# A change to a kernel

A Trainium2 kernel in raw Bass. Each change is traced through the code before it is run; then its result is given, and at the end why.

## The inputs

From the reference program:

~~~python
kernel_name = 'mk_adaln_d1_jaxref_r8_f7d8bc'
~~~

The reference program's inputs, by name, type and shape:

~~~text
L0_attn_x: float32 [16, 512, 128]
L0_attn_Win: float32 [128, 256]
L0_attn_bin_: float32 [256]
L0_attn_Bp: float32 [256, 16]
L0_attn_Cp: float32 [16, 256]
L0_attn_Dp: float32 [256]
L0_attn_Wout: float32 [256, 128]
L0_attn_bout: float32 [128]
L0_ffn_Wr: float32 [128, 8]
L0_ffn_br: float32 [8]
L0_ffn_W1: float32 [8, 128, 512]
L0_ffn_b1: float32 [8, 512]
L0_ffn_g1: float32 [8, 512]
L0_ffn_be1: float32 [8, 512]
L0_ffn_W2: float32 [8, 512, 128]
L0_ffn_b2: float32 [8, 128]
L0_ffn_g2: float32 [8, 128]
L0_ffn_be2: float32 [8, 128]
L0_c: float32 [16, 128]
L0_wmod: float32 [128, 768]
~~~

## The kernel

This version passes the check below. Parts that the changes do not touch are left out, as marked.

~~~python
from contextlib import ExitStack
import concourse.bass as bass
from concourse import mybir
def adaln_ssm_moe_kernel(nc, x_in, win_in, bin_in, bp_in, cp_in, dp_in, wout_in, bout_in, wr_in, br_in,
                         w1_in, b1_in, g1_in, be1_in, w2_in, b2_in, g2_in, be2_in, c_in, wmod_in, out):
    F32, F32R, BF16 = mybir.dt.float32, mybir.dt.float32r, mybir.dt.bfloat16
    I32, U32 = mybir.dt.int32, mybir.dt.uint32
    ALU = mybir.AluOpType
    ACT = mybir.ActivationFunctionType
    AX = mybir.AxisListType.X
    B, L, D = x_in.shape
    P = 128
    J = L // P
    T = B * L
    NT = T // P
    DI, NS = bp_in.shape
    CI = DI // P
    E, _, F = w1_in.shape
    CF = F // P
    TOPK = 2
    EPS = 1e-5
    DECAY = 0.9
    REGION = T + P
# ... lines 24 to 30 stand in the diff
    ROUND1 = (ROUND1_BATCHES * J * TOPK * P - E * (P - 1)) // P
    ROUND2 = EXPERT_TILES - ROUND1
    assert ROUND1 % 8 == 0 and GROUP_ENDS[-1] == B and max(ROUND1, ROUND2) <= P
    assert D == P and B % 8 == 0 and E * CF == 4 * J * TOPK
    x_v = x_in.rearrange("b l d -> (b l) d").rearrange("(n p) d -> p n d", p=P)
    out_v = out.rearrange("b l d -> (b l) d").rearrange("(n p) d -> p n d", p=P)
    rows_d = nc.dram_tensor("expert_rows", (SPARE + NSPARE * P, ROW), F32, kind="Internal").ap()
    results_d = nc.dram_tensor("expert_results", (TOPK * T, D), F32, kind="Internal").ap()
    results_v = results_d.rearrange("(n p k) d -> p n (k d)", p=P, k=TOPK)
# ... lines 40 to 42 left out
    with ExitStack() as ctx:
        def sb(name, shape, dt=F32):
            return ctx.enter_context(nc.sbuf_tensor(name, shape, dt))
        def sem(name):
            return ctx.enter_context(nc.semaphore(name))
        bank = [ctx.enter_context(nc.psum_tensor(f"bank{n}", [P, 512], F32)) for n in range(8)]
        X = sb("X", [P, NT, D])
        W1hi = sb("W1hi", [P, E, F], F32R)
        W1lo = sb("W1lo", [P, E, F], F32R)
        W2 = sb("W2", [P, E * CF, D])
        SLOTS = 8
        shifts = sb("shifts", [P, SLOTS, 3 * D])
        shifts_flat = shifts[:].rearrange("p n d -> p (n d)")
        gb_rows = sb("gb_rows", [P, B, D])
        win = sb("win", [P, DI])
# ... lines 58 to 64 stand in the diff
        dcol = sb("dcol", [P, CI])
        boutc = sb("boutc", [P, 1])
# ... lines 67 to 72 left out
        RESULTS = 8
# ... lines 74 to 92 left out
        b1hi = sb("b1hi", [E, F], F32R)
        b1_parts = sb("b1_parts", [P, E, F], F32R)
# ... lines 95 to 101 stand in the diff
        eps = sb("eps", [P, 1])
        root_of_eps = sb("root_of_eps", [P, 1])
# ... lines 104 to 107 left out
        token = sb("token", [P, NT])
        padding = sb("padding", [P, ROW])
# ... lines 110 to 126 left out
        nm = [sb(f"nm_{q}", [P, 2 * J]) for q in range(2)]
        ve12, sq12, hv12, rs12, nm12 = [sb(f"{name}_12", [P, 2, J]) for name in ("ve", "sq", "hv", "rs", "nm")]
# ... lines 129 to 135 stand in the diff
        besti = [sb(f"besti_{q}", [P, J, 8], U32) for q in range(2)]
        hot = [sb(f"hot_{q}", [P, J, TOPK, E]) for q in range(2)]
        hots = [sb(f"hots_{q}", [P, J + 1, E], BF16) for q in range(2)]
        region = sb("region", [P, E], BF16)
        placed = [sb(f"placed_{q}", [P, J, TOPK, E]) for q in range(2)]
        slot = [sb(f"slot_{k}", [P, J, TOPK], I32) for k in range(RING)]
        GROUPS = len(GROUP_ENDS)
        EE = GROUPS * E
        cnt = sb("cnt", [P, EE])
        cnt_i = sb("cnt_i", [P, GROUPS, E], I32)
# ... lines 146 to 152 stand in the diff
        W1E = 2
        w1_raw = [shifts_flat[:, q * W1E * F:(q + 1) * W1E * F].rearrange("p (e f) -> p e f", e=W1E) for q in range(2)]
# ... lines 155 to 158 left out
        past = sb("past", [P, EE])
        hop = sb("hop", [P, EE])
        full = sb("full", [P, E + EE])
        own_turn = sb("own_turn", [P, 1])
        spread = sb("spread", [P, 2, P])
        tile_e = sb("tile_e", [P, EXPERT_TILES])
        experts = sb("experts", [P, EXPERT_TILES], I32)
        tile_row = sb("tile_row", [P, EXPERT_TILES], I32)
        hrow = [sb(f"hrow_{n}", [P, ROW])[:] for n in range(SLOTS)]
# ... lines 168 to 179 left out
        VS = 8
        vs = [wmod[:, (2 + n) * D:(3 + n) * D] for n in range(4)] + [sb(f"vs_{n}", [P, D])[:] for n in range(4, VS)]
        second_gains = [t[0:E, :] for t in vs[VS - 2:]]
# ... lines 183 to 189 stand in the diff
        EARLY = EXPERT_TILES // 8 + 1 - EARLY_TURN
        FIRST_COMBINED = 50
        GB_PARTS = 4
# ... lines 193 to 198 stand in the diff
            return FIRST_COMBINED + 2 * (b * J + j)
        def pieces_at(i):
            return [(b, j) for b in range(EARLY) for j in range(J) if piece_tile(b, j) == i]
        assert all(tiles_for(b) + 11 <= piece_tile(b, 0) for b in range(EARLY))
# ... lines 203 to 207 left out
        shift_rows += [of[:, n * 3 * D:(n + 1) * 3 * D] for of in (xi_flat[1], mix_flat) for n in range(2)]
# ... lines 209 to 213 left out
        def pair_uses(i):
            return sum(pair(m) == pair(i) for m in range(min(i // 2 * 2 + 2, EXPERT_TILES)))
# ... lines 216 to 220 left out
        def last_user(i):
            return max((m for m in range(i) if ring(m) == ring(i)), default=None)
# ... lines 223 to 236 left out
        small_loaded = sem("small_loaded")
# ... lines 238 to 249 left out
        (n1_ready, t1_done, h1T_ready, xi0_done, xi1_done, xi0_ready, xi1_ready, z_done,
# ... lines 251 to 260 stand in the diff
        newton = [[sem(f"{what}{n}_ready") for what in ("sq", "hv", "rs")] for n in range(2)]
        cube_ready = sem("cube_ready")
        stats_ready, first_stats_ready, first_mv_ready = sem("stats_ready"), sem("first_stats_ready"), sem("first_mv_ready")
        rows_stored = [sem(f"rows_stored{k}") for k in range(RING)]
        sums_done, sums_copied, sums_stored, sums_loaded, w2_ready = (
            sem("sums_done"), sem("sums_copied"), sem("sums_stored"), sem("sums_loaded"), sem("w2_ready"))
        count_done, counts_ready, table_step, spread_ready, spread_done, table_ready, padding_stored = (
            sem("count_done"), sem("counts_ready"), sem("table_step"), sem("spread_ready"), sem("spread_done"),
            sem("table_ready"), sem("padding_stored"))
        hrow_loaded = [sem(f"hrow_loaded{n}") for n in range(SLOTS)]
        (t3_done, h3hi_ready, h3lo_ready, h_done, r_ready, tr_done, rT_ready, y_done, stf_ready, v0_ready, v_ready, sty_ready,
         vg_ready, vs_ready, y_ready, target_ready) = [sem(n) for n in (
# ... lines 273 to 275 left out
        results_stored = [sem(f"pair_of_results_stored{n}") for n in range(RESULTS)]
# ... lines 277 to 281 left out
        lead_ready, half_gate_ready, gates_ready, last_y_ready = sem("lead_ready"), sem("half_gate_ready"), sem("gates_ready"), sem("last_y_ready")
# ... lines 283 to 287 left out
        def on(i, n):
            return not isinstance(i, int) or 0 <= i < n
# ... lines 290 to 311 left out
        def tiles(b):
            return bass.ds(b * J, J)
        @block.sync
        def _(sp):
# ... lines 316 to 319 left out
            sp.dma_start(win[:], win_in).then_inc(small_loaded, 16)
            sp.dma_start(wout[:], wout_in.rearrange("(c p) d -> p c d", p=P)).then_inc(small_loaded, 16)
            sp.dma_start(bp[:], bp_in.rearrange("(c p) s -> p c s", p=P)).then_inc(small_loaded, 16)
            sp.dma_start(cp[:], cp_in).then_inc(small_loaded, 16)
# ... lines 324 to 330 stand in the diff
            sp.dma_start(be1r[:], be1_in.rearrange("e (c p) -> (e c) p", p=P)).then_inc(gains_loaded, 16)
# ... lines 332 to 357 left out
            sp.dma_start(means[:, 0:E, :], sums_d[1:2].broadcast_to([P, E, D])).then_inc(sums_loaded, 16)
# ... lines 359 to 361 left out
            sp.dma_start(b1_parts[0:1, :, :].bitcast(F32), b1hi[:].bitcast(F32)).then_inc(b1_stored, 16)
            sp.dma_start(b1_parts[1:2, :, :].bitcast(F32), b1lo[:].bitcast(F32)).then_inc(b1_stored, 16)
            sp.wait_ge(dve_setup, SETUP_PADDING)
            for n in range(NSPARE):
                sp.dma_start(rows_d[SPARE + n * P:SPARE + (n + 1) * P, :], padding[:]).then_inc(spare_stored, 16)
# ... lines 367 to 375 left out
            row_of, expert_of = {}, {}
# ... lines 377 to 390 left out
            for k in range(RING):
                sp.wait_ge(rows_stored[k], stored(ROUND1_BATCHES, k))
            def load_rows(i, n):
                sp.dma_start(hrow[n], rows_d[bass.ds(row_of[i], P), :]).then_inc(hrow_loaded[n], 16)
            SHIFT_LAG = SLOTS // 2
            def load_shifts(i):
                if i % AT_ONCE == 0:
# ... lines 398 to 405 stand in the diff
                    load_row_numbers(i)
                sp.wait_ge(t3_done, i + 1 - SLOTS)
                sp.wait_ge(target_ready, i + 1 - SLOTS)
# ... lines 409 to 415 left out
            def store_padding(e):
# ... lines 417 to 422 left out
                sp.dma_start(rows_d[bass.ds(count_of[e] + e * REGION, P), :], padding[:]).then_inc(padding_stored, 16)
# ... lines 424 to 431 left out
            for k in range(RING):
                sp.wait_ge(rows_stored[k], stored(B, k))
            def results_of(tiles_stored):
                for n in range(RESULTS):
                    last = max(i for i in range(tiles_stored) if pair(i) == n)
                    sp.wait_ge(results_stored[n], 16 * pair_uses(last))
            def load_early(b):
# ... lines 439 to 442 left out
                sp.dma_start(early01[b % 2], results_v[:, tiles(b), :]).then_inc(early_loaded[b % 2], 16)
            def store_early(b):
                sp.wait_ge(early_out_ready, (b + 1) * J)
                sp.dma_start(out_v[:, tiles(b), :], X[:, tiles(b), :]).then_inc(out_stored, 16)
# ... lines 447 to 467 left out
            def load_late(b):
                results_of(tiles_for(b))
                sp.dma_start(late01[b], results_v[:, tiles(b), :]).then_inc(late_loaded[b], 16)
# ... lines 471 to 482 left out
            def store_late(b):
                sp.wait_ge(late_out_ready, b - EARLY + 1)
                sp.dma_start(out_v[:, tiles(b), :], X[:, tiles(b), :]).then_inc(out_stored, 16)
# ... lines 486 to 498 left out
        def _(pool):
            nc.gpsimd.iota(offs[:], pattern=[[1, P]], base=0, channel_multiplier=-1).then_inc(pool_consts, 1)
            nc.gpsimd.iota(iota_ei[:], pattern=[[1, E]], base=0, channel_multiplier=0).then_inc(pool_consts, 1)
            nc.gpsimd.iota(token_i[:], pattern=[[TOPK * P, NT]], base=0, channel_multiplier=TOPK).then_inc(pool_consts, 1)
# ... lines 503 to 506 left out
            for n in range(E // W1E):
# ... lines 508 to 514 left out
                for m in range(PIECES):
                    cut = slice(m * width, (m + 1) * width)
                    pool.wait_ge(w1hi_ready, n * PIECES + m + 1)
                    ins = nc.gpsimd.tensor_tensor(W1lo[:, part, cut], w1_raw[n % 2][:, :, cut], W1hi[:, part, cut], ALU.subtract)
                ins.then_inc(w1lo_ready, 1)
            def rows_of(b):
                pool.wait_ge(rows_ready, b + 1)
                pool.wait_ge(ids_ready, b + 1)
                pool.wait_ge(slot_ready, b + 1)
                pool.nop(nofuse=True)
# ... lines 525 to 564 stand in the diff
                    pool.wait_ge(gb_loaded, 16 * GB_PARTS)
# ... lines 566 to 568 left out
                                        ALU.mult).then_inc(early_gb_ready, 1)
            def early_out_of(b, j):
# ... lines 571 to 584 stand in the diff
                for b, j in pieces_at(i - 1):
# ... lines 586 to 594 stand in the diff
                early_gb_of(EARLY - 1, j)
            for j in range(J):
                early_out_of(EARLY - 1, j)
        @block.scalar
        def _(act):
            act.wait_ge(c_loaded, 16)
# ... lines 601 to 607 stand in the diff
                act.wait_ge(dve_setup, SETUP_PADDING)
                nc.scalar.activation(b1hi[:], b1f[:], ACT.Copy).then_inc(act_setup, 1)
                nc.scalar.activation(onesr[:], onesf[:], ACT.Copy).then_inc(act_setup, 1)
# ... lines 611 to 616 left out
            def mixer_step(s, q, e, k):
# ... lines 618 to 622 left out
                if on(s - 2, B):
                    act.wait_ge(t2_done, s - 1)
                    nc.scalar.activation(h2T[q][:], bank[6][:], ACT.Identity, bias=mod[:, 3, bass.ds(s - 2, 1)],
                                         scale=mod[:, 4, bass.ds(s - 2, 1)]).then_inc(h2T_ready, 1)
# ... lines 627 to 641 left out
                if on(s - 2, B):
                    act.wait_ge(back_done, s - 1)
# ... lines 644 to 651 stand in the diff
                                         scale=mod[:, 2, bass.ds(s, 1)]).then_inc(mix_ready, 1)
                if on(s - 1, B):
                    normalise(s - 1, n2[1 - q], 0, rs[q], nm[q], range(J // 2, J)).then_inc(n2_ready, 1)
# ... lines 655 to 676 left out
            def transposed_r(s, q):
                act.wait_ge(tr_done, s)
                nc.scalar.activation(rT[1 - q][:], bank[3 * q][:], ACT.Copy).then_inc(rT_ready, 1)
            def expert_step(s, n):
                q = n % 2
                if on(s + 1, EXPERT_TILES):
                    act.wait_ge(t3_done, s + 2)
                    nc.scalar.activation(h3hi[1 - q][:], bank[7 - q][:, 0:P], ACT.Copy).then_inc(h3hi_ready, 1)
# ... lines 685 to 691 left out
                if on(s - 3, EXPERT_TILES):
                    act.wait_ge(v0_ready, s - 2)
                    if on(s - 5, EXPERT_TILES):
                        act.wait_ge(vg_ready, s - 4)
# ... lines 696 to 706 stand in the diff
                    act.wait_ge(mve_ready, s)
# ... lines 708 to 715 left out
            def write_late(b):
                act.wait_ge(late_total_done, b - EARLY + 1)
                nc.scalar.activation(X[:, tiles(b), :], late_total[b], ACT.Copy).then_inc(late_out_ready, 1)
# ... lines 719 to 727 left out
        def _(dve):
            vec = nc.vector
            done = [0]
            def mark(ins):
                ins.then_inc(dve_setup, 1)
                done[0] += 1
            dve.wait_ge(pool_consts, 5)
            vec.tensor_scalar(ident[:], offs[:], 0.0, None, ALU.is_equal)
# ... lines 736 to 738 left out
            vec.tensor_copy(token[:], token_i[:])
            vec.tensor_scalar(own_tile[:], offs[:, 0:1], -1.0, None, ALU.mult)
            vec.memset(begin_row[:, EE:EE + 1], float(SPARE))
            vec.memset(hots[0][:, J, :], 0.0)
# ... lines 743 to 753 stand in the diff
            assert done[0] == SETUP_CT
            def first_mods():
# ... lines 756 to 760 left out
                mark(vec.tensor_scalar(mod[:, 4, :], m[:, 4, :], 1.0, None, ALU.add))
                assert done[0] == SETUP_MOD
# ... lines 763 to 774 left out
            def gains_setup():
                dve.wait_ge(pe_setup, 4)
                vec.tensor_copy(g1T[:], bank[7][:, 0:E * CF])
                vec.tensor_scalar(be1_g1m[:, :, 1], bank[7][:, 0:E * CF], 1.0 / F, None, ALU.mult)
                mark(vec.tensor_copy(be1_g1m[:, :, 0], bank[7][:, E * CF:2 * E * CF]))
                assert done[0] == SETUP_SUMS
                dve.wait_ge(act_setup, 2)
                mark(vec.tensor_tensor(b1lo[:], b1f[:], b1hi[:], ALU.subtract))
                assert done[0] == SETUP_END
# ... lines 784 to 786 left out
            def table_step_done(ins):
# ... lines 788 to 794 stand in the diff
            def own_sums(parts):
                vec.tensor_reduce(own_e[:], past[:, 0:parts], axis=AX, op=ALU.add)
                table_step_done(vec.tensor_reduce(own_hop[:], hop[:, 0:parts], axis=AX, op=ALU.add))
            def own_first_row():
                table_step_done(vec.scalar_tensor_tensor(own_row[:], own_tile[:], float(P), own_hop[:], ALU.mult, ALU.add))
            def spread_out():
                vec.tensor_scalar(spread[:, 0, :], ident[:], own_e[:], None, ALU.mult)
                ins = vec.tensor_scalar(spread[:, 1, :], ident[:], own_row[:], None, ALU.mult)
# ... lines 803 to 832 left out
            def round2_table(n):
# ... lines 834 to 858 left out
                if n == 8:
                    passed(EE)
                if n == 9:
                    own_sums(EE)
                if n == 10:
                    vec.tensor_reduce(own_turn[:], past[:, E - 1:EE - E:E], axis=AX, op=ALU.add)
                    own_first_row()
                if n == 11:
                    vec.tensor_tensor(own_row[:], own_row[:], begin_row[:, 0:1], ALU.add)
                    table_step_done(vec.scalar_tensor_tensor(own_e[:], own_turn[:], -float(E), own_e[:], ALU.mult, ALU.add))
# ... lines 869 to 875 stand in the diff
            def first_stats(b, j):
# ... lines 877 to 910 left out
            def scale_w2(s, m):
                n = (s - W2_FROM) * W2_PIECES + m
                if 0 <= n < E * CF:
                    if n == 0:
                        dve.wait_ge(sums_loaded, 16)
                    ins = vec.scalar_tensor_tensor(W2[:, n:n + 1, :], W2[:, n:n + 1, :], g1T[:, n:n + 1],
# ... lines 917 to 925 left out
            def mixer_step(s, q, e, k):
# ... lines 927 to 931 left out
                k3 = (k - 3) % RING
# ... lines 933 to 940 left out
                    copy_sums(0)
# ... lines 942 to 949 stand in the diff
                round1_table(s, 0)
                if on(c, B):
                    dve.wait_ge(logit_ready, c + 1)
                    dve.nop(nofuse=True)
                    for j in range(J):
                        ins = vec.max(best[:, c * J + j, :], logit[p][:, j, :])
                    ins.then_inc(best_ready, 1)
                scale_w2(s, 1)
                round1_table(s, 1)
                if on(c, B):
                    dve.wait_ge(best_ready, c + 1)
                    dve.nop(nofuse=True)
                    for j in range(J):
                        ins = vec.max_index(besti[p][:, j, :], best[:, c * J + j, :], logit[p][:, j, :])
# ... lines 964 to 966 left out
                if on(c, B):
                    dve.wait_ge(besti_ready, c + 1)
                    vec.tensor_tensor(
                        hot[p][:], iota_e[:].rearrange("p (a b e) -> p a b e", a=1, b=1).broadcast_to([P, J, TOPK, E]),
                        besti[p][:, :, 0:TOPK].rearrange("p j (k o) -> p j k o", o=1).broadcast_to([P, J, TOPK, E]),
# ... lines 972 to 978 stand in the diff
                    xa = X[:, tiles(a), :]
# ... lines 980 to 986 stand in the diff
                    for j in range(J):
# ... lines 988 to 1029 left out
                if any_norm:
# ... lines 1031 to 1033 left out
                    if on(s - 3, B):
                        dve.wait_ge(n2_ready, s - 2)
# ... lines 1036 to 1043 left out
                if on(c, B):
                    dve.wait_ge(rank_done, c + 1)
                    if c in GROUP_ENDS[:-1]:
                        vec.tensor_copy(cnt_i[:, GROUP_ENDS.index(c), :], bank[7][:, COUNTS])
# ... lines 1048 to 1054 stand in the diff
                    first_mv(s + 3)
                refine(0)
# ... lines 1057 to 1061 left out
                if on(c, B):
                    dve.wait_ge(placed_ready, c + 1)
                    with nc.allow_low_precision(reason="one whole number below 2**24 and zeros"):
                        vec.tensor_reduce(slot[k3][:], placed[p][:], axis=AX, op=ALU.add).then_inc(slot_ready, 1)
# ... lines 1066 to 1077 left out
            dve.wait_ge(small_loaded, 16 * 9)
# ... lines 1079 to 1090 left out
            mark(ins)
            assert done[0] == SETUP_MIX
# ... lines 1093 to 1096 left out
            dve.wait_ge(best_ready, B)
            vec.tensor_tensor(lead[:], best[:, :, 0], best[:, :, 1], ALU.subtract).then_inc(lead_ready, 1)
            dve.wait_ge(table_ready, 1)
            def target_of(i, n):
# ... lines 1101 to 1113 stand in the diff
                k3 = ring(s - 3)
# ... lines 1115 to 1117 left out
                vec.scalar_tensor_tensor(wide(v0[p]), wide(bank[4 + p][:, 0:D]), rse[q][:, 0:1],
                                         wide(shift_rows[k3][:, 0:D]), ALU.mult, ALU.add).then_inc(v0_ready, 1)
# ... lines 1120 to 1132 stand in the diff
                dve.nop(nofuse=True)
                vec.bn_stats(sty[q][:], v[q][:]).then_inc(sty_ready, 1)
# ... lines 1135 to 1162 left out
            def expert_step(s, n):
# ... lines 1164 to 1167 left out
                if s == TABLE2_STEPS + 1:
                    dve.wait_ge(spread_done, 2)
# ... lines 1170 to 1203 left out
            def early_sum(b, j):
# ... lines 1205 to 1207 left out
                ins = vec.scalar_tensor_tensor(ysum[b % 2][:, j, :], early01[b % 2][:, j, D:2 * D],
                                               gate[:, 1, b * J + j:b * J + j + 1], y0g[b % 2][:, j, :], ALU.mult, ALU.add)
                ins.then_inc(early_sum_ready, 1)
            def late_sum(b, groups):
                for j in groups:
                    dve.wait_ge(early_y0g_ready, b * J + j + 1)
                    ins = vec.scalar_tensor_tensor(late_sums[b][:, j, :], late01[b][:, j, D:2 * D],
# ... lines 1215 to 1229 left out
            for h in range(2):
# ... lines 1231 to 1234 left out
                vec.tensor_tensor(late_sums[LAST][:, part, :], late_sums[LAST][:, part, :],
                                  gb_rows[:, LAST:B, :].broadcast_to([P, HALF, D]), ALU.mult).then_inc(last_gb_ready, 1)
# ... lines 1237 to 1239 left out
        def _(pe):
            mm, tr = nc.tensor.matmul, nc.tensor.transpose
            pe.wait_ge(dve_setup, SETUP_PADDING)
            pe.wait_ge(act_setup, 1)
            tr(bank[0][:, 0:B], c_act[:], ident[0:B, 0:B]).then_inc(pe_setup, 1)
# ... lines 1245 to 1252 left out
            mm(bank[4][0:B, D:2 * D], cT[:], wmod[:, 5 * D:6 * D], start=True, stop=True).then_inc(pe_setup, 1)
            keep_busy(3)
            pe.wait_ge(small_loaded, 16 * 9)
# ... lines 1256 to 1259 left out
            def gains():
                pe.wait_ge(gains_loaded, 48)
                tr(bank[7][:, 0:E * CF], g1r[:], ident[0:E * CF, 0:E * CF])
                tr(bank[7][:, E * CF:2 * E * CF], be1r[:], ident[0:E * CF, 0:E * CF]).then_inc(pe_setup, 1)
# ... lines 1264 to 1274 left out
            def transpose_batch(to, of):
                for j in range(J):
                    ins = tr(bank[to][:, j * P:(j + 1) * P], of(j), ident[:])
                return ins
            def mixer_step(s, q, e, k):
                p = 1 - q
                if on(s, B):
                    pe.wait_ge(h1T_ready, s + 1)
                    mm(bank[1][:], win[:, 0:P], h1T[q][:], start=True, stop=True).then_inc(xi0_done, 1)
                    mm(bank[2][:], win[:, P:2 * P], h1T[q][:], start=True, stop=True).then_inc(xi1_done, 1)
# ... lines 1285 to 1287 left out
                if on(s - 2, B):
                    pe.wait_ge(n2_ready, s - 1)
                    if on(s - 3, B):
# ... lines 1291 to 1304 stand in the diff
                        mm(acc[:, j + 1:J, :], ones[:], hots[p][:, j:j + 1, :].broadcast_to([P, J - 1 - j, E]),
# ... lines 1306 to 1308 left out
                    mm(acc, ones[:], hots[p][:, J:J + 1, :].broadcast_to([P, J, E]),
# ... lines 1310 to 1312 left out
                if on(s, B):
                    pe.wait_ge(xi0_ready, s + 1)
                    mm(bank[3][:], wz[:, 0, :], xi[q][:, 0, :], start=True, stop=False)
                    pe.wait_ge(xi1_ready, s + 1)
                    mm(bank[3][:], wz[:, 1, :], xi[q][:, 1, :], start=False, stop=False)
                    mm(bank[3][:, 1:L], wv[:, 0, :], xi[q][:, 0, 0:L - 1], start=False, stop=False)
                    mm(bank[3][:, 1:L], wv[:, 1, :], xi[q][:, 1, 0:L - 1], start=False, stop=True).then_inc(z_done, 1)
# ... lines 1320 to 1322 left out
                if on(s - 2, B):
                    pe.wait_ge(h2T_ready, s - 1)
# ... lines 1325 to 1333 stand in the diff
                if on(s - SUMS_FROM, E):
# ... lines 1335 to 1337 left out
            pe.wait_ge(x1_ready, B)
            mm(bank[5][:, 0:E], ones[:], hots[B % 2][:, J, :], start=True, stop=True).then_inc(count_done, 1)
            pe.wait_ge(placed_ready, B)
            pe.wait_ge(rows_ready, B)
# ... lines 1342 to 1346 left out
            def load_expert(i):
                _, values = nc.values_load_multi_w_load_instructions(
                    experts[0:1, i:i + 1], engines=(mybir.EngineType.PE,), min_val=0, max_val=E - 1,
                    skip_runtime_bounds_check_because="a count of experts, cut off at E - 1")
                expert_of[i] = values[0]
            def expert_step(s, n):
                q, p = n % 2, 1 - n % 2
# ... lines 1354 to 1360 stand in the diff
                    pe.wait_ge(h3lo_ready, s + 1)
                    if on(s - 2, EXPERT_TILES):
                        pe.wait_ge(r_ready, s - 1)
                    mm(h, onesr[:], b1_parts[:, bass.ds(e, 1), :], start=True, stop=False)
                    mm(h, h3hi[q][:], W1hi[:, bass.ds(e, 1), :], start=False, stop=False)
                    mm(h, h3hi[q][:], W1lo[:, bass.ds(e, 1), :], start=False, stop=False)
                    mm(h, h3lo[q][:], W1hi[:, bass.ds(e, 1), :], start=False, stop=True).then_inc(h_done, 1)
                if on(s + 1, EXPERT_TILES):
                    load_expert(s + 1)
                if on(s - 1, EXPERT_TILES):
                    pe.wait_ge(r_ready, s)
                    for ch in range(CF):
                        ins = tr(bank[3 * q][:, ch * P:(ch + 1) * P], r[p][:, ch * P:(ch + 1) * P], ident[:])
                    ins.then_inc(tr_done, 1)
                if on(s - 2, EXPERT_TILES):
                    e2 = expert_of[s - 2]
                    acc = bank[4 + q][:, 0:D].rearrange("p (o d) -> p o d", o=1)
                    pe.wait_ge(rT_ready, s - 1)
                    if on(s - 4, EXPERT_TILES):
# ... lines 1380 to 1386 stand in the diff
                    ins.then_inc(y_done, 1)
# ... lines 1388 to 1392 left out
            for b in range(EARLY, LAST):
                mm(late_total[b], ident[:], X[:, tiles(b), :], start=True, stop=False)
            for b in range(EARLY, LAST):
                pe.wait_ge(late_gb_ready, b - EARLY + 1)
                mm(late_total[b], ident[:], late_sums[b], start=False, stop=True).then_inc(late_total_done, 1)
# ... lines 1398 to 1416 left out
~~~

## The check

Each version is built for the chip and then run in the instruction-level simulator with its race detector on. The run must end, and the outputs must be finite and agree with the reference within bounds. A version can fail by a data race, a semaphore race, a deadlock, NaN or inf, wrong values, a read of memory that it has not written, or a refusal by the build. The simulator fills memory that was never written with NaN and refuses most reads of bytes that still belong to an earlier tile.

## Change 1, to the kernel above

~~~diff
--- before.py
+++ after.py
@@ -24,7 +24,10 @@
     EXPERT_TILES = TOPK * NT + E - 1
     SPARE = E * REGION
     NSPARE = EXPERT_TILES - TOPK * NT
-    ROW = D + 2
+    TAGS = 2
+    ROW = TAGS + D
+    TOKEN, EXPERT, H = slice(0, 1), slice(1, 2), slice(TAGS, TAGS + D)
+    LOGITS = slice(TAGS + D, TAGS + D + E)
     NOWHERE = 65536.0
     ROUND1_BATCHES = 4
     GROUP_ENDS = (ROUND1_BATCHES, 7, 10, 13, 14, 15, 16)
@@ -58,7 +61,6 @@
         wout = sb("wout", [P, CI, D])
         wz = sb("wz", [P, CI, D])
         wv = sb("wv", [P, CI, D])
-        wr = sb("wr", [P, E])
         br = sb("br", [P, E])
         wmod = sb("wmod", [P, 6 * D])
         bcol = sb("bcol", [P, CI])
@@ -95,7 +97,9 @@
         onesr = sb("onesr", [P, P], F32R)
         onesf = sb("onesf", [P, P])
         offs = sb("offs", [P, P], I32)
-        ident = sb("ident", [P, P])
+        WIDE = P + E
+        ident_wr = sb("ident_wr", [P, WIDE])
+        ident, wr = ident_wr[:, 0:P], ident_wr[:, P:WIDE]
         before = sb("before", [P, P], BF16)
         ones = sb("ones", [P, P], BF16)
         decay = sb("decay", [P, L])
@@ -129,7 +133,7 @@
         n2 = [sb(f"n2_{q}", [P, J, D]) for q in range(2)]
         h2T = [sb(f"h2T_{q}", [P, L]) for q in range(2)]
         RING = 5
-        rows_ring = sb("rows_ring", [P, RING, J, ROW])
+        rows_ring = sb("rows_ring", [P, RING, J, TAGS + WIDE])
         rows = [rows_ring[:, k, :, :] for k in range(RING)]
         logit = [sb(f"logit_{q}", [P, J, E]) for q in range(2)]
         best = sb("best", [P, NT, 8])
@@ -146,7 +150,6 @@
         nt_i = sb("nt_i", [P, EE], I32)
         nt_f = sb("nt_f", [P, EE])
         ends = sb("ends", [P, EE])
-        ones_e = sb("ones_e", [P, EE])
         jump = sb("jump", [P, EE])
         step_of = sb("step_of", [P, EE])
         begin_row = sb("begin_row", [P, EE + 1])
@@ -183,7 +186,11 @@
         TARGETS = 32
         target = [sb(f"target_{n}", [P, 1], I32) for n in range(TARGETS)]
         gate = sb("gate", [P, TOPK, NT])
-        COUNTS = slice(2 * J * E, 2 * J * E + E)
+        ACC = slice(WIDE, WIDE + J * E)
+        COUNTS = slice(WIDE + J * E, WIDE + J * E + E)
+        TABLE = WIDE + J * E + E
+        back = bank[6][:, 0:(J - 1) * WIDE].rearrange("p (j c) -> p j c", c=WIDE)
+        back_last = bank[7][:, 0:WIDE].rearrange("p (j c) -> p j c", c=WIDE)
         y0g = n1
         ysum = n2
         EARLY_TURN = 6
@@ -193,6 +200,13 @@
         LAST = B - 1
         HALF = J // 2
         LAST_SHIFTED = EXPERT_TILES - 5
+        DIRECT = range(8, 48)
+        def direct(i):
+            return i in DIRECT or i >= LAST_SHIFTED
+        def added_on_vector(i):
+            return sum(direct(m) for m in range(i + 1))
+        def added_on_gpsimd(i):
+            return sum(not direct(m) for m in range(i + 1))
         def tiles_for(b):
             return GROUP_ENDS[[b < end for end in GROUP_ENDS].index(True)] * J * TOPK + E - 1
         def piece_tile(b, j):
@@ -251,10 +265,10 @@
          scan_ready, mix_ready, mix_done) = [sem(n) for n in (
              "n1_ready", "t1_done", "h1T_ready", "xi0_done", "xi1_done", "xi0_ready", "xi1_ready", "z_done",
              "scan_ready", "mix_ready", "mix_done")]
-        (x1_ready, n2_ready, t2_done, h2T_ready, back_done, logit_done, rows_ready, logit_ready, best_ready,
+        (x1_ready, n2_ready, t2_done, h2T_ready, back_done, rows_ready, logit_ready, best_ready,
          besti_ready, hot_ready, hots_ready, carry_ready, rank_done, placed_ready, slot_ready,
          ids_ready) = [sem(n) for n in (
-             "x1_ready", "n2_ready", "t2_done", "h2T_ready", "back_done", "logit_done", "rows_ready", "logit_ready",
+             "x1_ready", "n2_ready", "t2_done", "h2T_ready", "back_done", "rows_ready", "logit_ready",
              "best_ready", "besti_ready", "hot_ready", "hots_ready", "carry_ready", "rank_done",
              "placed_ready", "slot_ready", "ids_ready")]
         mv_ready, ve_ready, guess_ready, nm_ready = [sem(n) for n in ("mv_ready", "ve_ready", "guess_ready", "nm_ready")]
@@ -324,7 +338,7 @@
             sp.dma_start(bcol[:], bin_in.rearrange("(c p) -> p c", p=P), allow_slow_non_contiguous=True).then_inc(small_loaded, 16)
             sp.dma_start(dcol[:], dp_in.rearrange("(c p) -> p c", p=P), allow_slow_non_contiguous=True).then_inc(small_loaded, 16)
             sp.dma_start(boutc[:], bout_in.rearrange("(p o) -> p o", o=1), allow_slow_non_contiguous=True).then_inc(small_loaded, 16)
-            sp.dma_start(wr[:], wr_in).then_inc(small_loaded, 16)
+            sp.dma_start(wr, wr_in).then_inc(small_loaded, 16)
             sp.dma_start(br[:], br_in.rearrange("(o e) -> o e", o=1).broadcast_to([P, E])).then_inc(small_loaded, 16)
             sp.dma_start(X[:, J:NX, :], x_v[:, J:NX, :]).then_inc(x_loaded[0], 16)
             sp.dma_start(g1r[:], g1_in.rearrange("e (c p) -> (e c) p", p=P)).then_inc(gains_loaded, 16)
@@ -398,8 +412,10 @@
                     load_expert_numbers(i)
                 if i == SLOTS:
                     sp.wait_ge(b1_stored, 32)
-                if last_user(i) is not None:
-                    sp.wait_ge(y_ready, last_user(i) + 1)
+                if last_user(i) is not None and direct(last_user(i)):
+                    sp.wait_ge(last_y_ready, added_on_vector(last_user(i)))
+                elif last_user(i) is not None:
+                    sp.wait_ge(y_ready, added_on_gpsimd(last_user(i)))
                 sp.dma_start(shift_rows[ring(i)], shifts_d[bass.ds(expert_of[i], 1), :].broadcast_to([P, 3 * D])).then_inc(shifts_loaded[shift_lane(i)], 16)
             def load_next(i):
                 if i % AT_ONCE == 0:
@@ -525,40 +541,36 @@
             def store_rows(q, n):
                 nc.gpsimd.indirect_dma_start(
                     out=rows_d, out_offset=bass.IndirectOffsetOnAxis(ap=slot[q][:, n // TOPK, n % TOPK:n % TOPK + 1], axis=0),
-                    in_=rows[q][:, n // TOPK, :], in_offset=None).then_inc(rows_stored[q], 16)
+                    in_=rows[q][:, n // TOPK, 0:ROW], in_offset=None).then_inc(rows_stored[q], 16)
             def store_batch(b, q):
                 rows_of(b)
                 for n in range(J * TOPK):
                     store_rows(q, n)
             def add_shift(i):
                 k = ring(i)
-                pool.wait_ge(vs_ready, i + 1)
+                pool.wait_ge(vs_ready, added_on_gpsimd(i))
                 if last_user(i) is not None:
                     pool.wait_ge(results_stored[k // 2], 16 * pair_uses(last_user(i)))
                 nc.gpsimd.tensor_tensor(wide(y[k]), wide(vs[i % VS]), wide(shift_rows[k][:, 2 * D:3 * D]), ALU.add).then_inc(y_ready, 1)
             def store_results(i):
                 k = ring(i)
                 pool.wait_ge(target_ready, i + 1)
-                if i >= LAST_SHIFTED:
-                    pool.wait_ge(last_y_ready, i + 1 - LAST_SHIFTED)
+                if direct(i):
+                    pool.wait_ge(last_y_ready, added_on_vector(i))
                 else:
-                    pool.wait_ge(y_ready, i + 1)
+                    pool.wait_ge(y_ready, added_on_gpsimd(i))
                 pool.nop(nofuse=True)
                 nc.gpsimd.indirect_dma_start(
                     out=results_d, out_offset=bass.IndirectOffsetOnAxis(ap=target[i % TARGETS][:], axis=0),
                     in_=y[k], in_offset=None, bounds_check=TOPK * T - 1, oob_is_err=False,
                 ).then_inc(results_stored[k // 2], 16)
-            for b in range(B - 2):
+            for b in range(B - 1):
                 store_batch(b, b % RING)
-            rows_of(B - 2)
-            for n in range(J * TOPK):
-                store_rows((B - 2) % RING, n)
-                if n % 2 == 1:
-                    add_shift(n // 2)
             rows_of(B - 1)
             for n in range(J * TOPK):
                 store_rows((B - 1) % RING, n)
-                add_shift(J + n)
+                if n < DIRECT[0]:
+                    add_shift(n)
             def early_gb_of(b, j):
                 pool.wait_ge(early_sum_ready, b * J + j + 1)
                 if b == 0 and j == 0:
@@ -571,14 +583,10 @@
                 x_part = X[:, b * J + j:b * J + j + 1, :]
                 pool.wait_ge(early_gb_ready, b * J + j + 1)
                 nc.gpsimd.tensor_tensor(x_part, x_part, early_gb[b % 2][:, j:j + 1, :], ALU.add).then_inc(early_out_ready, 1)
-            ADDED = J + J * TOPK
-            for i in range(J):
+            assert DIRECT[0] <= J * TOPK and DIRECT[-1] < FIRST_COMBINED
+            for i in range(DIRECT[-1] + 1):
                 store_results(i)
-            for i in range(ADDED, ADDED + ADDED // 2):
-                add_shift(i)
-                for n in range(2):
-                    store_results(J + 2 * (i - ADDED) + n)
-            BEHIND = ADDED + ADDED // 2
+            BEHIND = DIRECT[-1] + 1
             for i in range(BEHIND, LAST_SHIFTED):
                 for b, j in pieces_at(i):
                     early_gb_of(b, j)
@@ -586,9 +594,8 @@
                     if b < EARLY - 1:
                         early_out_of(b, j)
                 add_shift(i)
-                if i == BEHIND:
-                    store_results(i - 2)
-                store_results(i - 1)
+                if i > BEHIND:
+                    store_results(i - 1)
             for i in range(LAST_SHIFTED - 1, EXPERT_TILES):
                 store_results(i)
             for j in range(J):
@@ -601,7 +608,7 @@
             nc.scalar.activation(c_act[:], c_sb[:], ACT.Silu).then_inc(act_setup, 1)
             act.wait_ge(dve_setup, SETUP_PADDING)
             for e in range(E):
-                ins = nc.scalar.activation(b1_parts[:, e, :], padding[:, 0:1].broadcast_to([P, F]), ACT.Copy)
+                ins = nc.scalar.activation(b1_parts[:, e, :], padding[:, TAGS:TAGS + 1].broadcast_to([P, F]), ACT.Copy)
             ins.then_inc(b1_zeroed, 1)
             def split_b1():
                 act.wait_ge(gains_loaded, 48)
@@ -644,8 +651,8 @@
                     k2 = (k - 2) % RING
                     if on(s - 2 - RING, B):
                         act.wait_ge(rows_stored[k2], stored(s - 2, k2))
-                    nc.scalar.activation(rows[k2][:, :, 0:D], bank[6][:].rearrange("p (j d) -> p j d", j=J),
-                                         ACT.Copy).then_inc(rows_ready, 1)
+                    nc.scalar.activation(rows[k2][:, 0:J - 1, TAGS:], back, ACT.Copy)
+                    nc.scalar.activation(rows[k2][:, J - 1:J, TAGS:], back_last, ACT.Copy).then_inc(rows_ready, 1)
                 if on(s, B):
                     act.wait_ge(scan_ready, s + 1)
                     nc.scalar.activation(mixT[q][:], scan[q][:], ACT.Identity, bias=ga_bout[:, bass.ds(s, 1)],
@@ -696,11 +703,11 @@
                     nc.scalar.activation(v[1 - q][:], v0[1 - q], ACT.Relu).then_inc(v_ready, 1)
                 if on(s - 1, EXPERT_TILES) and s < EXPERT_TILES:
                     transposed_r(s, q)
-                if on(s - 6, LAST_SHIFTED):
+                if on(s - 6, EXPERT_TILES) and not direct(s - 6):
                     act.wait_ge(vg_ready, s - 5)
                     act.wait_ge(rse_ready, s - 2)
-                    if on(s - 6 - VS, EXPERT_TILES):
-                        act.wait_ge(y_ready, s - 5 - VS)
+                    if on(s - 6 - VS, EXPERT_TILES) and not direct(s - 6 - VS):
+                        act.wait_ge(y_ready, added_on_gpsimd(s - 6 - VS))
                     nc.scalar.activation(vs[(s - 6) % VS], vg[q][:], ACT.Copy, scale=rse[q][:, 1:2]).then_inc(vs_ready, 1)
                 if on(s - 1, EXPERT_TILES) or on(s - 4, EXPERT_TILES):
                     both = norms(s)
@@ -743,11 +750,10 @@
             vec.tensor_scalar(region[0:P // 2, :], iota_ei[0:P // 2, :], float(REGION // P - 1), None, ALU.mult)
             vec.tensor_scalar(region[P // 2:P, :], iota_ei[P // 2:P, :], float(REGION // P + 1), None, ALU.mult)
             vec.memset(onesf[:], 1.0)
-            vec.memset(ones_e[:], 1.0)
             vec.memset(eps[:], EPS)
             mark(vec.memset(padding[:], 0.0))
             dve.wait_ge(dve_setup, 1)
-            mark(vec.memset(padding[:, D:D + 1], NOWHERE))
+            mark(vec.memset(padding[:, TOKEN], NOWHERE))
             assert done[0] == SETUP_PADDING
             dve.wait_ge(pe_setup, 1)
             mark(vec.tensor_copy(cT[:], bank[0][:, 0:B]))
@@ -788,7 +794,7 @@
                 ins.then_inc(table_step, 1)
                 ticks[0] += 1
             def ends_of(parts):
-                table_step_done(vec.tensor_tensor_scan(ends[:, 0:parts], ones_e[:, 0:parts], nt_f[:, 0:parts], 0.0, ALU.mult, ALU.add))
+                table_step_done(vec.tensor_tensor_scan(ends[:, 0:parts], onesf[:, 0:parts], nt_f[:, 0:parts], 0.0, ALU.mult, ALU.add))
             def passed(parts):
                 vec.tensor_scalar(past[:, 0:parts], ends[:, 0:parts], own_tile[:], None, ALU.is_le)
                 table_step_done(vec.scalar_tensor_tensor(hop[:, 0:parts], ends[:, 0:parts], own_tile[:], jump[:, 0:parts], ALU.is_le, ALU.mult))
@@ -869,7 +875,7 @@
                 if n == 12:
                     spread_out()
             def write_table(of, begin, end):
-                tile_of, row_of = of[:, P:P + end - begin], of[:, 2 * P:2 * P + end - begin]
+                tile_of, row_of = of[:, TABLE:TABLE + end - begin], of[:, TABLE + P:TABLE + P + end - begin]
                 vec.tensor_copy(tile_e[:, begin:end], tile_of)
                 vec.tensor_scalar(experts[:, begin:end], tile_of, float(E - 1), None, ALU.min)
                 vec.tensor_scalar(tile_row[:, begin:end], row_of, 0.0, float(SPARE + (NSPARE - 1) * P), ALU.max, ALU.min).then_inc(table_ready, 1)
@@ -942,8 +948,8 @@
                 if s == SUMS_FROM + E:
                     copy_sums(1)
                 if on(c, B):
-                    dve.wait_ge(logit_done, c + 1)
-                    vec.tensor_tensor(logit[p][:], bank[7][:, 0:J * E].rearrange("p (j e) -> p j e", j=J),
+                    dve.wait_ge(rows_ready, c + 1)
+                    vec.tensor_tensor(logit[p][:], rows[k3][:, :, LOGITS],
                                       br[:].rearrange("p (o e) -> p o e", o=1).broadcast_to([P, J, E]),
                                       ALU.add).then_inc(logit_ready, 1)
                 scale_w2(s, 0)
@@ -972,7 +978,7 @@
                         ALU.is_equal).then_inc(hot_ready, 1)
                     if on(c - RING, B):
                         dve.wait_ge(rows_stored[k3], stored(c, k3))
-                    vec.tensor_copy(rows[k3][:, :, D], token[:, tiles(c)])
+                    vec.tensor_copy(rows[k3][:, :, 0], token[:, tiles(c)])
                     dve.wait_ge(hot_ready, c + 1)
                     vec.tensor_tensor(hots[p][:, 0:J, :], hot[p][:, :, 0, :], hot[p][:, :, 1, :], ALU.add).then_inc(hots_ready, 1)
                 if on(a, B):
@@ -980,7 +986,7 @@
                     dve.wait_ge(mix_done, s)
                     vec.tensor_tensor(xa, xa, bank[5][:].rearrange("p (j d) -> p j d", j=J), ALU.add).then_inc(x1_ready, 1)
                 if on(c, B):
-                    vec.tensor_copy(rows[k3][:, :, D + 1], besti[p][:, :, 0]).then_inc(ids_ready, 1)
+                    vec.tensor_copy(rows[k3][:, :, 1], besti[p][:, :, 0]).then_inc(ids_ready, 1)
                 if on(a, B):
                     dve.wait_ge(x1_ready, s)
                     dve.nop(nofuse=True)
@@ -1048,7 +1054,7 @@
                     if c == TABLE1_WRITTEN:
                         write_table(bank[7], 0, ROUND1)
                     vec.tensor_tensor(placed[p][:], hot[p][:],
-                                      bank[7][:, J * E:2 * J * E].rearrange("p (j o e) -> p j o e", j=J, o=1)
+                                      bank[7][:, ACC].rearrange("p (j o e) -> p j o e", j=J, o=1)
                                       .broadcast_to([P, J, TOPK, E]), ALU.mult).then_inc(placed_ready, 1)
                 cube()
                 if following:
@@ -1101,13 +1107,14 @@
                 dve.wait_ge(hrow_loaded[n], (i + SLOTS - n) * (16 // SLOTS))
                 if i >= TARGETS:
                     dve.wait_ge(results_stored[pair(i - TARGETS)], 16 * pair_uses(i - TARGETS))
-                vec.tensor_scalar(target[i % TARGETS][:], hrow[n][:, D + 1:D + 2], tile_e[:, i:i + 1],
-                                  hrow[n][:, D:D + 1], ALU.not_equal, ALU.add).then_inc(target_ready, 1)
+                vec.tensor_scalar(target[i % TARGETS][:], hrow[n][:, EXPERT], tile_e[:, i:i + 1],
+                                  hrow[n][:, TOKEN], ALU.not_equal, ALU.add).then_inc(target_ready, 1)
             def last_y(i, p):
                 k = ring(i)
                 dve.wait_ge(vg_ready, i + 1)
                 dve.wait_ge(rse_ready, i + 4)
-                dve.wait_ge(results_stored[k // 2], 16 * pair_uses(last_user(i)))
+                if last_user(i) is not None:
+                    dve.wait_ge(results_stored[k // 2], 16 * pair_uses(last_user(i)))
                 vec.scalar_tensor_tensor(wide(y[k]), wide(vg[p][:]), rse[p][:, 1:2], wide(shift_rows[k][:, 2 * D:3 * D]),
                                          ALU.mult, ALU.add).then_inc(last_y_ready, 1)
             def values(s, q, p):
@@ -1120,13 +1127,13 @@
             def reciprocals(s, p):
                 both = norms(s - 1)
                 dve.wait_ge(sde_ready, s - 1)
-                if on(s - 7, LAST_SHIFTED):
-                    dve.wait_ge(vs_ready, s - 6)
+                if on(s - 7, EXPERT_TILES) and not direct(s - 7):
+                    dve.wait_ge(vs_ready, added_on_gpsimd(s - 7))
                 vec.reciprocal(rse[p][:, both], sde[p][:, both]).then_inc(rse_ready, 1)
             def scaled(s, p):
                 vec.scalar_tensor_tensor(wide(vg[p][:]), wide(v[p][:]), mve[p][:, 1, 0:1], wide(shift_rows[ring(s - 5)][:, D:2 * D]),
                                          ALU.subtract, ALU.mult).then_inc(vg_ready, 1)
-                if s - 5 >= LAST_SHIFTED:
+                if direct(s - 5):
                     last_y(s - 5, p)
             def value_stats(s, q):
                 dve.wait_ge(v_ready, s - 3)
@@ -1291,14 +1298,14 @@
                         pe.wait_ge(rows_ready, s - 2)
                     transpose_batch(6, lambda j: n2[q][:, j, :]).then_inc(t2_done, 1)
                 if on(s - 3, B):
-                    acc = bank[7][:, J * E:2 * J * E].rearrange("p (j e) -> p j e", j=J)
+                    acc = bank[7][:, ACC].rearrange("p (j e) -> p j e", j=J)
                     pe.wait_ge(hots_ready, s - 2)
                     if isinstance(s, int) and s - 3 in GROUP_ENDS[:-1]:
                         pe.wait_ge(carry_ready, s - 3)
                         mm(bank[7][:, COUNTS], ones[:], hots[p][:, J, :], start=True, stop=True)
                     if isinstance(s, int) and s - 3 == TABLE1_WRITTEN:
                         pe.wait_ge(spread_ready, 1)
-                        mm(bank[7][:, P:3 * P], onesf[:], spread[:].rearrange("p t i -> p (t i)"), start=True, stop=True).then_inc(spread_done, 1)
+                        mm(bank[7][:, TABLE:TABLE + 2 * P], onesf[:], spread[:].rearrange("p t i -> p (t i)"), start=True, stop=True).then_inc(spread_done, 1)
                     mm(acc, before[:], hots[p][:, 0:J, :], start=True, stop=False)
                     mm(acc, ones[:], region[:].rearrange("p (o e) -> p o e", o=1).broadcast_to([P, J, E]), start=False, stop=False)
                     for j in range(J - 1):
@@ -1325,9 +1332,9 @@
                     if on(s - 3, B):
                         pe.wait_ge(placed_ready, s - 2)
                     for j in range(J):
-                        ins = mm(bank[7][:, j * E:(j + 1) * E], h2T[q][:, j * P:(j + 1) * P], wr[:], start=True, stop=True)
-                    ins.then_inc(logit_done, 1)
-                    transpose_batch(6, lambda j: h2T[q][:, j * P:(j + 1) * P]).then_inc(back_done, 1)
+                        ins = mm(back[:, j, :] if j < J - 1 else back_last[:, 0, :], h2T[q][:, j * P:(j + 1) * P], ident_wr[:],
+                                 start=True, stop=True)
+                    ins.then_inc(back_done, 1)
                 if isinstance(s, int) and s == -1:
                     gains()
                     keep_busy(3)
@@ -1354,7 +1361,7 @@
                 if on(s + 1, EXPERT_TILES):
                     row_slot = (n + 1) % SLOTS
                     pe.wait_ge(hrow_loaded[row_slot], (s + 1 + SLOTS - row_slot) * (16 // SLOTS))
-                    tr(bank[6 + p][:, 0:P], hrow[row_slot][:, 0:D], ident[:]).then_inc(t3_done, 1)
+                    tr(bank[6 + p][:, 0:P], hrow[row_slot][:, H], ident[:]).then_inc(t3_done, 1)
                 if on(s, EXPERT_TILES):
                     e = expert_of[s]
                     h = bank[1 + q][:].rearrange("p (o f) -> p o f", o=1)
@@ -1380,7 +1387,7 @@
                         pe.wait_ge(v0_ready, s - 3)
                     if s == TABLE2_STEPS:
                         pe.wait_ge(spread_ready, 2)
-                        mm(bank[5][:, P:3 * P], onesf[:], spread[:].rearrange("p t i -> p (t i)"), start=True, stop=True).then_inc(spread_done, 1)
+                        mm(bank[5][:, TABLE:TABLE + 2 * P], onesf[:], spread[:].rearrange("p t i -> p (t i)"), start=True, stop=True).then_inc(spread_done, 1)
                     for ch in range(CF):
                         ins = mm(acc, rT[q][:, ch * P:(ch + 1) * P], W2[:, bass.ds(e2 * CF + ch, 1), :],
                                  start=(ch == 0), stop=(ch == CF - 1))
~~~

### Trace

1. Hunks in order.
 - Row layout becomes two tags then H; TOKEN, EXPERT, H and LOGITS slices are named.
 - `ident` and `wr` become views of `ident_wr`; `rows_ring` rows widen to `TAGS + WIDE`; `ones_e` goes.
 - Bank 7 columns ACC, COUNTS and TABLE move; `back` is in bank 6 and `back_last` in bank 7.
 - DIRECT tiles 8..47 are added on VectorE, with two counting functions.
 - `logit_done` goes; the `wr` DMA and SP's shift-slot wait change.
 - GpSimd: row store cut to `0:ROW`, `add_shift`, `store_results`, loop schedule.
 - ScalarE: zero source of `b1_parts`, two-part copy of rows, `vs` condition.
 - VectorE: padding tag, scan operand, table columns, logits source, tag columns, placed source, target, `last_y`, reciprocals, `scaled`.
 - TensorE: ACC and TABLE columns, merged logit/back matmul, H slice for t3.

2. Sizes. Bank 3 takes `1:L` in one bank and h uses F columns of a 512 bank, so L = F = 512 is the natural reading. Then J = 4, CF = 4, and `E * CF == 4 * J * TOPK` gives E = 8. GROUP_ENDS[-1] gives B = 16, NT = 64, EXPERT_TILES = 135, LAST_SHIFTED = 130. WIDE = 136. `back` covers 0:408 of bank 6 and `back_last` 0:136 of bank 7. ACC is 136:168, COUNTS 168:176, TABLE 176, ending at 432. All fit 512 columns. ROUND2 = 111 fits each 128-column half. In bank 5 the table starts at 176, past acc's 0:128.

3. Row layout. `rows_ring` rows are 138 wide and LOGITS is 130:138. ScalarE writes 2:138 in shapes [P,3,136] and [P,1,136], matching the PSUM views. VectorE writes columns 0 and 1. The scatter sends 0:130, which is ROW. `hrow` is 130 wide, token 0, expert 1, H 2:130. Padding has NOWHERE at column 0, so the zero for `b1_parts` must come from elsewhere: `padding[:, TAGS:TAGS + 1]` is 0.0, after `SETUP_PADDING`. The layout agrees end to end.

4. `ident_wr`. VectorE writes 0:128, the DMA writes 128:136, disjoint bytes. TensorE waits `small_loaded, 16 * 9`, and the nine small loads include wr. The removed `ones_e` memset carried no mark, so setup counts hold. `onesf[:, 0:parts]` needs at most EE = 56 of 128 columns, all 1.0.

5. Does the merged matmul compute both? `h2T` slice transposed times `[I | wr]` gives the h row and its logits. Each is a single `start=True, stop=True`. The Trainium skill's PSUM page says first_mm clears bits, not data, over the bank. Bank 7's acc group for batch s-3 has finished in TensorE order before `back_last` is issued, and no open group loses its bits. COUNTS and TABLE matmuls precede the acc group and keep their data. The fp32 output and SBUF operands are legal.

6. Can ScalarE's new bank 7 read meet TensorE or VectorE there? For batch c = s-3: TensorE writes ACC after `hots_ready, s - 2`; hots follows hot, best and logit, and logit waits `rows_ready, c + 1`, incremented by the second ScalarE copy. So the bank 7 read of batch c has ended. TensorE writes `back_last` of batch s-2 after `placed_ready, s - 2`, so VectorE's cnt, table and placed reads are done; ScalarE reads only after `back_done`. At s = 2 no ACC read exists yet. Bank 6 is rewritten by t2 only after `rows_ready, s - 2`, and `back` overwrites it after `h2T_ready`. At the end TensorE waits `placed_ready, B` and `rows_ready, B` before t3 takes both banks. No conflict.

7. One increment for two copies: ScalarE is strict FIFO, and the count rises on the second. Does waiting on `rows_ready` at VectorE step s close a cycle? It needs ScalarE step s-1, which needs TensorE step s-1, whose deepest VectorE need is `placed_ready, s - 3` from VectorE step s-1. No cycle. Reuse of a ring row five batches later: ScalarE waits `rows_stored`, whose DMA needed `ids_ready`, issued after the logits read.

8. Counts. `added_on_gpsimd(7)` = 8, (48) = 9, (129) = 90. `added_on_vector(8)` = 1, (47) = 40, (130) = 41, (134) = 45. ScalarE increments `vs_ready` once per tile not direct, GpSimd `y_ready` likewise, VectorE `last_y_ready` once per direct tile, all ascending. Every printed wait uses the matching count. Hidden waits on these names cannot be checked.

9. GpSimd order: adds 0..7 between the eight last stores, store_results 0..47, add 48 with no store, add 49 then store 48, up to add 129 then store 128, then stores 129..134. Each tile once. The last row store needs only tile 6's add, a round 1 tile (ROUND1 = 24), so round 2 loads are not needed for it.

10. `last_y` at step s for i = s-5 waits `rse_ready, i + 4` = s-1, which is what the reciprocals of step s make the count; ScalarE's s-2 for tile s-6 is the same i + 4. `rse[p]` column 1 belongs to tile s-5 through `norms(s - 1)`. The order of the two calls in `expert_step` is left out. The tail used the same function. Tiles 8.. with no earlier user skip the store wait, others wait for the pair's stores, so y is free.

11. Is the skipped `y_ready` wait safe when ScalarE writes `vs[0]` for tile 48? Tile 40 was direct; the last GpSimd reader was tile 0. `results_stored[k // 2]` with eight semaphores bounds the ring at 16. SP waits `y_ready` for tile 0 before refilling that shift slot; VectorE reads the refill and signals `v0_ready` to ScalarE long before 48. Tiles 1..7 follow likewise. Tile 56 waits 9, tile 48's add.

12. `reciprocals` skips `vs_ready` when s-7 is direct: then only VectorE read `rse[p]` and `vg[p]`, and its wait on `sde_ready` covers those reads. At s-7 = 7 it waits 8, at 48 it waits 9. For SP, a direct last user is covered by `last_y_ready`, which follows all of VectorE's reads of that slot. Tile 16's `last_y` needs store 0, issued after add 7, which needs step 13 at most. No circular wait.

13. Growth is 640 bytes in the ring less 224 for `ones_e`, small. The riskiest new accesses are ScalarE's read of bank 7 beside VectorE, closed by `placed_ready, s - 2` before `back_done`, and the unguarded `vs` reuse at 48, closed by the shift-slot chain. What remains is left-out lines that may use these counts. The forecast is a pass.

Verdict before the run: it passes the check (chance of passing: 77 in 100).

### Result

The version passed the check. It also gave the right result on a Trainium2 chip.

## Why change 1 passed

A near version deadlocked:

~~~text
DeadlockException: Deadlock detected!
simulate(): machine quiescent with 13 timeline(s) still parked — deadlock:
  Core 0: DVE waits for ACT, ACT waits for DVE.
  Core 0: DVE is stuck at I-8580 (Reciprocal, kernel.py:1132): vs_ready (Sem218) is 8 and must be >= 9. ACT I-5542 (Activation, kernel.py:711) would add 1, but comes 240 instructions after I-5104, where ACT is stuck; 81 more instructions would add to it.
  Core 0: ACT is stuck at I-5104 (Activation, kernel.py:703): vg_ready (Sem217) is 10 and must be >= 11. DVE I-8581 (TensorScalarPtr, kernel.py:1134) would add 1, but comes 1 instruction after I-8580, where DVE is stuck; 124 more instructions would add to it.
  Core 0: SP is s
~~~

From that version to this one:

~~~diff
--- before.py
+++ after.py
@@ -1128,11 +1128,11 @@
                 both = norms(s - 1)
                 dve.wait_ge(sde_ready, s - 1)
-                if on(s - 7, LAST_SHIFTED):
-                    dve.wait_ge(vs_ready, s - 6)
+                if on(s - 7, EXPERT_TILES) and not direct(s - 7):
+                    dve.wait_ge(vs_ready, added_on_gpsimd(s - 7))
                 vec.reciprocal(rse[p][:, both], sde[p][:, both]).then_inc(rse_ready, 1)
             def scaled(s, p):
                 vec.scalar_tensor_tensor(wide(vg[p][:]), wide(v[p][:]), mve[p][:, 1, 0:1], wide(shift_rows[ring(s - 5)][:, D:2 * D]),
                                          ALU.subtract, ALU.mult).then_inc(vg_ready, 1)
-                if s - 5 >= LAST_SHIFTED:
+                if direct(s - 5):
                     last_y(s - 5, p)
             def value_stats(s, q):
~~~

The easiest break is the handshake over `rse[p]` and `vg[p]` in `reciprocals`. ScalarE increments `vs_ready` only for tiles that are not direct: 0..7, then 48..129. The wait in `reciprocals` must count the same way, and `if on(s - 7, EXPERT_TILES) and not direct(s - 7)` with `added_on_gpsimd(s - 7)` does: 8 for tile 7, none for 8..47, 9 for tile 48.

The near version kept `on(s - 7, LAST_SHIFTED)` and `vs_ready, s - 6`. At s = 15 it asks 9, but ScalarE adds nothing for tile 8. The message shows this at the Reciprocal: "vs_ready (Sem218) is 8 and must be >= 9". The next increment stands 240 instructions after ScalarE's stuck one, with 81 more after it: tile 48, then 49..129. ScalarE is stuck at `vg_ready` >= 11, which is `s - 4` at the same s = 15; I-8581, directly behind the stuck Reciprocal, would supply it.

Skipping the wait is safe because, for a direct tile, `last_y` on VectorE reads `vg[p]` and `rse[p]` instead of ScalarE, and VectorE's wait on `sde_ready` covers those reads before the overwrite. The Trainium skill calls VectorE's queue strict FIFO but does not let its DRAIN cover read-after-write; `last_y` has waits on `vg_ready` and `rse_ready` for that. The last changed line, `if direct(s - 5)`, supplies those `last_y` calls and the `last_y_ready` increments that `store_results` awaits. A version lacking only that line was not run.

The trace in hindsight. The forecast was right. Step 12 decided it: it found the skip for direct tiles in `reciprocals` and the values 8 and 9; step 8 supplied the counts, and the message's 1 + 81 later increments match its 90 less 8.

One detail is incomplete. Step 12 says "Tile 16's last_y needs store 0". Taking the trace's ring of 16, `pair_uses(0)` counts over tiles 0 and 1, so the wait is 32: stores 0 and 1. Both are issued after add 7, so the conclusion stands.

Step 13 named other accesses as riskiest, not this wait. Step 10 left the call order open; the near message shows the Reciprocal directly before the `scaled` instruction. Steps 11 and 12 rest on the left-out `ring` and `pair`. The pass settles these for the simulator, and the given chip run had the right result.

To carry over. When some tiles of a pipeline move to another engine, list every wait on the old engine's semaphore, and check that it counts only the remaining increments, at the first moved tile and the first one after them, and that users of a moved tile are ordered after the new engine instead, as in `store_results`.
